# A change to a kernel

A Trainium2 kernel in raw Bass. Each change is traced through the code before it is run; then its result is given, and at the end why.

## The inputs

From the reference program:

~~~python
kernel_name = 'mk_early_fusion_embed_d2_tok_img768_r4_28ceae'
~~~

The reference program's inputs, by name, type and shape:

~~~text
x: float32 [32, 3, 96, 96]
x_txt: int32 [32, 128]
mask_BS_i2_0: int32 [32, 128]
L0_tok_W_repr: float32 [5, 3]
L0_tok_b_repr: float32 [5]
L0_tok_W_proj: float32 [5, 192, 256]
L0_tok_b_proj: float32 [5, 192]
L0_txt_token_table: float32 [8000, 192]
L0_txt_segm_table: float32 [3, 192]
L0_attn_Wqkv: float32 [576, 192]
L0_attn_Wproj: float32 [192, 192]
L0_attn_Wv: float32 [16, 256]
L0_attn_bv: float32 [16]
L0_ffn_gate_weight: float32 [8, 192]
L0_ffn_w1: float32 [8, 192, 768]
L0_ffn_b1: float32 [8, 768]
L0_ffn_w2: float32 [8, 768, 192]
L0_ffn_b2: float32 [8, 192]
L1_attn_Wq: float32 [192, 192]
L1_attn_bq: float32 [192]
L1_attn_Wk: float32 [192, 192]
L1_attn_bk: float32 [192]
L1_attn_Wv: float32 [192, 192]
L1_attn_bv: float32 [192]
L1_attn_Wo: float32 [192, 192]
L1_attn_bo: float32 [192]
L1_attn_rel_emb: float32 [65, 16]
L1_ffn_gate_w: float32 [8, 192]
L1_ffn_gate_b: float32 [8]
L1_ffn_W1: float32 [8, 192, 192]
L1_ffn_B1: float32 [8, 192]
L1_ffn_W3: float32 [8, 192, 192]
L1_ffn_B3: float32 [8, 192]
L1_ffn_W2: float32 [8, 96, 192]
L1_ffn_B2: float32 [8, 192]
L1_ffn_Ws1: float32 [192, 192]
L1_ffn_Bs1: float32 [192]
L1_ffn_Ws3: float32 [192, 192]
L1_ffn_Bs3: float32 [192]
L1_ffn_Ws2: float32 [96, 192]
L1_ffn_Bs2: float32 [192]
~~~

## The kernel

This version passes the check below. Parts that the changes do not touch are left out, as marked.

~~~python
from contextlib import ExitStack
import numpy as np
import concourse.bass as bass
from concourse import mybir
F32 = mybir.dt.float32
I32 = mybir.dt.int32
BF16 = mybir.dt.bfloat16
ALU = mybir.AluOpType
ACT = mybir.ActivationFunctionType
AX = mybir.AxisListType.X
B = 32
NI = 36
NT = 128
T = NI + NT
S = B * T
# ... lines 16 to 27 left out
SETS = [(i * L, (i + 1) * L - 1) for L in (16, 32, 64, 128) for i in range(T // L)]
NS = len(SETS)
NC = NS + 1
NG = HG * NC
# ... lines 32 to 56 left out
def wait_reuse(eng, sem, value):
    if not (isinstance(value, int) and value <= 0):
        eng.wait_ge(sem, value)
# ... lines 60 to 62 left out
def build_attention0(nc, h_in, h_out, c):
    with ExitStack() as ctx:
        def sb(name, shape):
            return ctx.enter_context(nc.sbuf_tensor("a0_" + name, shape, F32))
        def ps(name, shape):
            return ctx.enter_context(nc.psum_tensor("a0_" + name, shape, F32))
        def sem(name):
            return nc.alloc_semaphore(name="a0_" + name)
# ... lines 71 to 73 left out
        ident = sb("ident", [128, 128])
# ... lines 75 to 130 left out
        p_c = p_q[0:GF, 0, 0:G * T].rearrange("p (g t) -> p g t", g=G)
# ... lines 132 to 174 left out
        consts = [(ident[:], c["ident"]), (wqkv[:], c["wqkv"]), (wproj[:], c["wproj"]),
# ... lines 176 to 323 left out
        def _(act):
            act.wait_ge(const_in, 16 * len(consts))
            def normalise(b, p):
                act.wait_ge(shift_ready, b + 1)
                wait_reuse(act, xt_done, b)
                for j in range(2):
                    i = nc.scalar.activation(xn[:, j, :], hb[:, j, :], ACT.Identity, bias=shift[:, j:j + 1],
                                             scale=rstd[:, j:j + 1])
# ... lines 332 to 336 left out
            def copy_qkv(i):
                def part(b, p):
# ... lines 339 to 370 left out
        def _(pe):
# ... lines 372 to 382 left out
            def project_in(i):
                def part(b, p):
# ... lines 385 to 394 left out
            def heads_out(b, p, r):
                g, odd = ROUNDS[r]
                wait_reuse(pe, outer_ready, NRD * b + r)
                for a in range(3):
                    for m in range(NM):
                        rows = slice(32 * m, 32 * m + 32)
# ... lines 401 to 418 left out
            def logits(b, p):
# ... lines 420 to 423 left out
                for j in range(2):
                    for g in range(G):
                        at = j * 228 + g * NG
# ... lines 427 to 475 left out
QB = 8
# ... lines 477 to 482 left out
QG = 3
NGR = -(-NSLOT // QG)
REL_W = T + (NQ - 1) * QB
FAR = 32
# ... lines 487 to 493 left out
def build_attention1(nc, h_in, h_out, c, slots):
    with ExitStack() as ctx:
        def sb(name, shape):
            return ctx.enter_context(nc.sbuf_tensor("a1_" + name, shape, F32))
        def ps(name, shape):
            return ctx.enter_context(nc.psum_tensor("a1_" + name, shape, F32))
        def sem(name):
            return nc.alloc_semaphore(name="a1_" + name)
        ident = sb("ident", [128, 128])
# ... lines 503 to 515 left out
        rel = sb("rel", [128, REL_W])
# ... lines 517 to 544 left out
        p_s = ps("p_s", [128, 2, 512])
        p_t = ps("p_t", [128, 2, 512])
        p_c = ps("p_c", [128, 512])
# ... lines 548 to 586 left out
        consts = [(ident[:], c["ident"]), (wqk[:], c["wqk"]), (wv[:], c["wv"]), (wo[:], c["wo"]),
# ... lines 588 to 653 left out
        def _(dve):
# ... lines 655 to 677 left out
            def block_queries(i):
                def part(b, p):
# ... lines 680 to 695 left out
            def copy_turned(k):
                def part(b, p):
# ... lines 698 to 704 left out
            def main(b, p, place):
                for k in range(NGR):
                    place((k, 0))
                    dve.wait_ge(scores_done, NGR * b + k + 1)
                    n, rows = len(slots_of(k)), slots_of(k)[-1][1]
# ... lines 710 to 741 left out
        def _(act):
# ... lines 743 to 760 left out
            def copy_turned(k):
                def part(b, p):
# ... lines 763 to 769 left out
            def main(b, p, place):
                for k in range(NGR):
                    act.wait_ge(ntop_ready, NGR * b + k + 1)
                    wait_reuse(act, turned, NGR * b + k - 2)
                    for sl, rows in slots_of(k):
                        at = QG * k + sl
# ... lines 776 to 783 left out
        def _(pe):
# ... lines 785 to 802 left out
            def spread_queries(i):
                def part(b, p):
# ... lines 805 to 808 left out
                    for odd in range(2):
                        for k in range(2):
                            h = (4 * i + 2 * k + odd) % 8
                            rows = slice(h // 2 * 32, h // 2 * 32 + 32)
# ... lines 813 to 825 left out
            def turn(k):
                def part(b, p):
# ... lines 828 to 836 left out
            def main(b, p, place):
                def scores(k):
# ... lines 839 to 851 left out
                    for sl, j, n, quad in tiles_of(k):
                        left = n >= NRIGHT
                        lo, hi = (QB * n - FAR, T) if left else (0, QB * n + QB + FAR)
                        at = REL_W - T - QB * n
# ... lines 856 to 894 left out
NTILE = S // 128
CH = 4
NCH = NTILE // CH
E0 = 8
# ... lines 899 to 903 left out
PC = 256
NCHK = -(-(KEPT + 8 * (PC - 1) - PC + 1) // PC)
MAX_CH = -(-S // PC)
SLOTS = NCHK * PC // 128
SL = 6
ROUND = 1.5 * 2 ** 23
def in_pairs(eng, step):
    for p in range(2):
        step(p, p)
    with eng.Fori(1, NTILE // 2) as pair:
        for p in range(2):
            step(pair * 2 + p, p)
    step(NTILE - 1, 0)
@stage
def build_norm(nc, pre, h_in, ident_in, gate_in, t, n_gate, order, more):
    with ExitStack() as ctx:
        def sb(name, shape):
            return ctx.enter_context(nc.sbuf_tensor(pre + name, shape, F32))
        def sem(name):
            return nc.alloc_semaphore(name=pre + name)
        h, xt, logits, ident = t["h"], t.get("xt"), t["logits"], t["ident"]
# ... lines 925 to 936 left out
        loaded = sem("loaded")
# ... lines 938 to 954 left out
        def _(sp):
# ... lines 956 to 959 left out
            sp.dma_start(wg[:], gate_in).then_inc(loaded, 16)
            sp.dma_start(ident[:], ident_in).then_inc(loaded, 16)
# ... lines 962 to 972 left out
        def _(dve):
# ... lines 974 to 979 left out
            nc.vector.tensor_tensor(gap[:], stats[:, :, 1], stats[:, :, 4], ALU.subtract).then_inc(vec, 1)
# ... lines 981 to 988 left out
            for i in range(NTILE):
                nc.vector.tensor_scalar(t["rows"][:, i, 0:D], h[:, i, :], mean[:, i:i + 1], rstd[:, i:i + 1],
                                        ALU.subtract, ALU.mult).then_inc(xn_ready, 1)
# ... lines 992 to 1003 left out
        def _(pe):
            pe.wait_ge(loaded, 32)
# ... lines 1006 to 1027 left out
def expert_softmax(nc, dve, vec, at, exp_done, logits, shifted, stat, n):
    wide = [128, NTILE, n]
    nc.vector.tensor_reduce(stat[:], logits[:], AX, ALU.max).then_inc(vec, 1)
    dve.wait_ge(vec, at + 1)
# ... lines 1032 to 1034 left out
    nc.vector.reduce_sum(stat[:], shifted[:], AX).then_inc(vec, 1)
    dve.wait_ge(vec, at + 3)
    nc.vector.reciprocal(stat[:], stat[:]).then_inc(vec, 1)
    dve.wait_ge(vec, at + 4)
    nc.vector.tensor_tensor(logits[:], shifted[:], stat[:].unsqueeze(2).broadcast_to(wide), ALU.mult
                            ).then_inc(vec, 1)
    dve.wait_ge(vec, at + 5)
    return at + 5
@stage
def build_gate0(nc, c, t):
    with ExitStack() as ctx:
        def sb(name, shape, dt=F32):
            return ctx.enter_context(nc.sbuf_tensor("g0_" + name, shape, dt))
        def sem(name):
            return nc.alloc_semaphore(name="g0_" + name)
# ... lines 1050 to 1058 left out
        before = sb("before", [128, E0 * NTILE])
# ... lines 1060 to 1069 left out
        p_c = ctx.enter_context(nc.psum_tensor("g0_p_c", [128, 512], F32))
        p_r = ctx.enter_context(nc.psum_tensor("g0_p_r", [128, 512], F32))
        p_t = ctx.enter_context(nc.psum_tensor("g0_p_t", [128, 512], F32))
        loaded = sem("loaded")
# ... lines 1074 to 1087 left out
        def _(sp):
            for dst, src in ((bits[:], c["bits"]), (bits_f[:], c["bits_f"]), (ones[:], c["ones"]),
                             (lower[:], c["lower"])):
                sp.dma_start(dst, src).then_inc(loaded, 16)
# ... lines 1092 to 1096 left out
        def _(dve):
            dve.wait_ge(loaded, 64)
            at = expert_softmax(nc, dve, vec, 0, exp_done, logits, shifted, stat, E0)
            nc.vector.tensor_copy(score[:], logits[:].rearrange("p t e -> p e t")).then_inc(vec, 1)
            nc.vector.memset(found[:], 0).then_inc(vec, 1)
            dve.wait_ge(vec, at + 2)
            with dve.Fori(0, NP) as i:
# ... lines 1104 to 1114 left out
                nc.vector.tensor_reduce(kept[:], fits[:], AX, ALU.max).then_inc(kept_ready, 1)
# ... lines 1116 to 1123 left out
            nc.vector.tensor_scalar(room[:], p_c[:, 3:4], -1.0, float(KEPT), ALU.mult, ALU.add).then_inc(vec, 1)
            nc.vector.tensor_copy(tie_rank[:], p_t[:, 0:E0 * NTILE]).then_inc(vec, 1)
            dve.wait_ge(vec, at + 4)
            nc.vector.tensor_tensor_scan(before[:], ones[:, 0:1].broadcast_to([128, E0 * NTILE]), tie_rank[:], 0.0,
                                         ALU.mult, ALU.add).then_inc(vec, 1)
            dve.wait_ge(vec, at + 5)
            nc.vector.tensor_tensor(before[:], before[:], tie_rank[:], ALU.subtract).then_inc(vec, 1)
            dve.wait_ge(vec, at + 6)
            nc.vector.tensor_tensor(tie_rank[:], p_r[:, 0:E0 * NTILE], before[:], ALU.add).then_inc(vec, 1)
            dve.wait_ge(vec, at + 7)
            nc.vector.scalar_tensor_tensor(before[:], tie_rank[:], room[:], ties[:].rearrange("p e t -> p (e t)"),
                                           ALU.is_lt, ALU.mult).then_inc(vec, 1)
            dve.wait_ge(vec, at + 8)
            nc.vector.tensor_tensor(above[:], above[:], before[:].rearrange("p (e t) -> p e t", e=E0), ALU.add
                                    ).then_inc(vec, 1)
            dve.wait_ge(vec, at + 9)
# ... lines 1140 to 1142 left out
        def _(pe):
            pe.wait_ge(loaded, 64)
            with pe.Fori(0, NP) as i:
                pe.wait_ge(counted, i + 1)
                nc.tensor.matmul(p_c[:, 0:3], ones[:], count[:], start=True, stop=True).then_inc(summed, 1)
# ... lines 1148 to 1151 left out
            nc.tensor.matmul(p_t[:, 0:E0 * NTILE], ones[:], flat, start=True, stop=True).then_inc(ranks_done, 1)
@stage
def build_gate1(nc, c, t):
    with ExitStack() as ctx:
        def sb(name, shape, dt=F32):
            return ctx.enter_context(nc.sbuf_tensor("g1_" + name, shape, dt))
        def sem(name):
            return nc.alloc_semaphore(name="g1_" + name)
        E, GR, ET, FAR_OFF = E1 - 1, (E1 - 1) // 2, (E1 - 1) * NTILE, 65536.0
        logits, sel, slot, rows, late = t["logits"], t["sel"], t["slot"], t["rows"], t["late"]
# ... lines 1162 to 1168 left out
        earlier = sb("earlier", [128, GR, GR])
# ... lines 1170 to 1175 left out
        hot = [sb(f"hot{k}", [128, NTILE, E]) for k in range(2)]
        lower = sb("lower", [128, 128])
        iota = sb("iota", [128, 128])
# ... lines 1179 to 1182 left out
        before = sb("before", [128, E, NTILE])
# ... lines 1184 to 1187 left out
        base = sb("base", [128, E])
        pos = sb("pos", [128, E, NTILE])
# ... lines 1190 to 1192 left out
        last = sb("last", [128, NTILE])
        over = sb("over", [128, NCH1, E - 1])
        chunk_f = sb("chunk_f", [128, NCH1])
        p_r = ctx.enter_context(nc.psum_tensor("g1_p_r", [128, 512], F32))
        p_t = ctx.enter_context(nc.psum_tensor("g1_p_t", [128, 512], F32))
        loaded = sem("loaded")
        table_in = sem("table_in")
        ones_ready = sem("ones_ready")
        sel_ready = sem("sel_ready")
# ... lines 1202 to 1206 left out
        def _(sp):
            sp.dma_start(bias[:], c["gate_b"].broadcast_to([128, E])).then_inc(loaded, 16)
            sp.dma_start(earlier[:], c["earlier"]).then_inc(loaded, 16)
            sp.dma_start(number[:], c["number"].broadcast_to([128, E])).then_inc(loaded, 16)
# ... lines 1211 to 1217 left out
        def _(pe):
            pe.wait_ge(table_in, 64)
            pe.wait_ge(ones_ready, 1)
            pe.wait_ge(sel_ready, 1)
            flat = sel[:].rearrange("p e t -> p (e t)")
            nc.tensor.matmul(p_t[:, 0:ET], ones[:], flat, start=True, stop=True)
            nc.tensor.matmul(p_r[:, 0:ET], lower[:], flat, start=True, stop=True).then_inc(counted, 1)
# ... lines 1225 to 1229 left out
        def _(dve):
            steps = [0]
            def link(ins):
                steps[0] += 1
                ins.then_inc(vec, 1)
                dve.wait_ge(vec, steps[0])
# ... lines 1236 to 1238 left out
            def ranks(x, n, out):
                a = better[:].rearrange("p t i j -> p t (i j)")[:, :, 0:n * n].rearrange("p t (i j) -> p t i j", i=n)
                q = equal[:].rearrange("p t i j -> p t (i j)")[:, :, 0:n * n].rearrange("p t (i j) -> p t i j", i=n)
                for i in range(n):
                    mine = x[:, :, i:i + 1].broadcast_to([128, NTILE, n])
                    nc.vector.tensor_tensor(a[:, :, i, :], x, mine, ALU.is_gt).then_inc(vec, 1)
                    nc.vector.tensor_tensor(q[:, :, i, :], x, mine, ALU.is_equal).then_inc(vec, 1)
# ... lines 1246 to 1255 left out
            dve.wait_ge(loaded, 48)
# ... lines 1257 to 1275 left out
            nc.vector.tensor_tensor(sel[:].rearrange("p e t -> p t e"), hot[0][:], hot[1][:], ALU.add
                                    ).then_inc(sel_ready, 1)
            dve.wait_ge(table_in, 64)
            dve.wait_ge(sel_ready, 1)
# ... lines 1280 to 1285 left out
                                         starts[:].unsqueeze(1).broadcast_to([128, E, NTILE]), ALU.is_gt))
            link(nc.vector.tensor_tensor_scan(flat, ones[:, 0:1].broadcast_to([128, ET]), tot[:], 0.0,
                                              ALU.mult, ALU.add))
            side(nc.vector.reduce_sum(n_ch[:], above[:], AX))
            link(nc.vector.tensor_tensor(flat, flat, tot[:], ALU.subtract))
            side(nc.vector.tensor_tensor_scan(end_ch[:], ones[:, 0:E], n_ch[:], 0.0, ALU.mult, ALU.add))
            link(nc.vector.tensor_tensor(pos[:], p_r[:, 0:ET].rearrange("p (e t) -> p e t", e=E), before[:], ALU.add))
            link(nc.vector.tensor_tensor(base[:], end_ch[:], n_ch[:], ALU.subtract))
            side(nc.vector.tensor_tensor(over[:], iota[:, 0:NCH1].unsqueeze(2).broadcast_to([128, NCH1, E - 1]),
                                         end_ch[:, 0:E - 1].unsqueeze(1).broadcast_to([128, NCH1, E - 1]), ALU.is_ge))
            link(nc.vector.scalar_tensor_tensor(base[:], base[:], 128.0, before[:, :, 0], ALU.mult, ALU.subtract))
            link(nc.vector.tensor_tensor(pos[:], pos[:], base[:].unsqueeze(2).broadcast_to([128, E, NTILE]), ALU.add))
            side(nc.vector.scalar_tensor_tensor(low[:], pos[:], -FAR_OFF, sel[:], ALU.add, ALU.mult))
            link(nc.vector.tensor_tensor(high[:], pos[:], sel[:], ALU.mult))
            side(nc.vector.tensor_reduce(first[:], low[:].rearrange("p e t -> p t e"), AX, ALU.min))
            link(nc.vector.tensor_reduce(last[:], high[:].rearrange("p e t -> p t e"), AX, ALU.max))
            side(nc.vector.tensor_scalar(slot[:, 0, :], first[:], FAR_OFF, None, ALU.add))
            side(nc.vector.tensor_copy(slot[:, 1, :], last[:]))
            side(nc.vector.tensor_tensor(low[:], low[:], first[:].unsqueeze(1).broadcast_to([128, E, NTILE]),
                                         ALU.is_equal))
            link(nc.vector.tensor_tensor(high[:], high[:], last[:].unsqueeze(1).broadcast_to([128, E, NTILE]),
                                         ALU.is_equal))
            side(nc.vector.tensor_tensor(low[:], low[:], prob, ALU.mult))
            link(nc.vector.tensor_tensor(high[:], high[:], prob, ALU.mult))
            side(nc.vector.reduce_sum(rows[:, :, D], low[:].rearrange("p e t -> p t e"), AX))
            side(nc.vector.reduce_sum(late[:, :, 0], high[:].rearrange("p e t -> p t e"), AX))
            side(nc.vector.tensor_copy(rows[:, :, D + 1], dest[:, 0, :]))
            side(nc.vector.tensor_copy(late[:, :, 1], dest[:, 1, :]))
# ... lines 1314 to 1374 stand in the diff
                sp.dma_start(dst, src).then_inc(loaded, 16)
            sp.dma_start(rows[0:S, :].rearrange("(t p) f -> p t f", p=128), t["rows"][:]).then_inc(stored, 16)
            sp.dma_start(h_out[0:S, :].rearrange("(t p) f -> p t f", p=128), t["h"][:]).then_inc(stored, 16)
            sp.wait_ge(cleared, 2)
            sp.dma_start(rows[S:S + 256, :].rearrange("(t p) f -> p t f", p=128), zeros[:, :, 0:rows.shape[1]]
                         ).then_inc(stored, 16)
            sp.dma_start(h_out[S:S + 256, :].rearrange("(t p) f -> p t f", p=128), zeros[:, :, 0:D]
                         ).then_inc(stored, 16)
            sp.wait_ge(stored, 64)
        @block.gpsimd
# ... lines 1385 to 1390 stand in the diff
            def link(ins):
                steps[0] += 1
                ins.then_inc(vec, 1)
                dve.wait_ge(vec, steps[0])
            nc.vector.tensor_scalar(sel[:], gate[:, :, 0:E].rearrange("p t e -> p e t"), 0.0, None, ALU.is_gt
# ... lines 1396 to 1436 stand in the diff
            for at, n in ((2, GF), (3, w2_rows)):
# ... lines 1438 to 1470 stand in the diff
            pe.wait_ge(cleared, 2)
            pe.wait_ge(sel_ready, 1)
# ... lines 1473 to 1488 stand in the diff
def in_rounds(eng, step):
    for s in range(SL):
        step(0, s)
    with eng.Fori(1, NCHK // SL - 1) as i:
        for s in range(SL):
            step(i, s)
    for s in range(SL):
        step(NCHK // SL - 1, s)
@stage
def build_sparse0(nc, c, t, rows, h_out):
    with ExitStack() as ctx:
        def sb(name, shape, dt=F32):
            return ctx.enter_context(nc.sbuf_tensor("s0_" + name, shape, dt))
        def sem(name):
            return nc.alloc_semaphore(name="s0_" + name)
        NR = 3
        B1, B2 = M0 * D, M0 * D + M0
        RW = rows.shape[1]
        table, chosen = t["table"], t["chosen"]
        w1_rows, w2_rows = c["w1"], c["w2"]
        at = [sb(f"at{s}", [128, 4], I32) for s in range(SL)]
        x = [[sb(f"x{s}{a}", [128, RW]) for a in range(2)] for s in range(SL)]
        w1 = [sb(f"w1{s}", [GF, G * H0]) for s in range(SL)]
        w2 = [sb(f"w2{s}", [128, B2 + D]) for s in range(SL)]
        xt = [sb(f"xt{s}", [GF, G, PC]) for s in range(2)]
        hid = [sb(f"hid{k}", [128, PC]) for k in range(NR)]
        one = sb("one", [128, 1])
# ... lines 1516 to 1542 left out
        def _(pool):
# ... lines 1544 to 1562 left out
            def step(i, s):
                ch = SL * i + s
                pool.wait_ge(y_ready, ch + 1)
                wait_reuse(pool, scattered, 32 * ch)
                carry(1, ch)
                for a in range(2):
                    nc.gpsimd.indirect_dma_start(h_out[:, :],
                                                 bass.IndirectOffsetOnAxis(ap=at[s][:, a:a + 1], axis=0),
                                                 y[s][a][:], None, compute_op=ALU.add).then_inc(scattered, 16)
                nxt = ahead(i, s, SL - 1)
                if nxt:
                    gather(*nxt)
# ... lines 1575 to 1579 left out
        def _(dve):
# ... lines 1581 to 1587 left out
            def step(i, s):
                ch = SL * i + s
                dve.wait_ge(x_in[s], 32 * i + 32)
                for a in range(2):
                    nc.vector.tensor_tensor(picked[:, a, :], x[s][a][:, D:D + E0],
                                            chosen[:, bass.ds(ch, 1), :].rearrange("p a e -> p (a e)"), ALU.mult
                                            ).then_inc(picked_ready, 1)
                dve.wait_ge(picked_ready, 2 * ch + 2)
                nc.vector.reduce_sum(gate_s[s][:], picked[:], AX).then_inc(gate_ready, 1)
                nxt = ahead(i, s, 1)
                if nxt:
                    copy_xt(*nxt)
                dve.wait_ge(gate_ready, ch + 1)
                dve.wait_ge(second_done, M0 * ch + M0)
                wait_reuse(dve, y_ready, ch)
                nc.vector.tensor_tensor(with_b2[:], p_y[:, s % 2, 0:2 * D].rearrange("p (a f) -> p a f", a=2),
                                        w2[s][:, B2:B2 + D].unsqueeze(1).broadcast_to([128, 2, D]), ALU.add
                                        ).then_inc(b2_added, 1)
                dve.wait_ge(b2_added, ch + 1)
                for a in range(2):
                    v = nc.vector.tensor_scalar(y[s][a][:], with_b2[:, a, :], gate_s[s][:, a:a + 1], None,
                                                ALU.mult)
                v.then_inc(y_ready, 1)
                nxt = ahead(i, s, SL - 1)
                if nxt:
                    indices(*nxt)
# ... lines 1614 to 1618 left out
        def _(act):
            def step(i, s):
                ch = SL * i + s
                act.wait_ge(w2_in[s], 16 * i + 16)
                for k in range(M0):
                    act.wait_ge(first_done, M0 * ch + k + 1)
                    wait_reuse(act, second_done, M0 * ch + k - NR + 1)
                    nc.scalar.activation(hid[k % NR][:], p_h[:, k % 2, 0:PC], ACT.Gelu_apprx_tanh,
                                         bias=w2[s][:, B1 + k:B1 + k + 1]).then_inc(gelu_done, 1)
            in_rounds(act, step)
        @block.tensor
        def _(pe):
# ... lines 1631 to 1648 left out
            def second(i, s, k):
# ... lines 1650 to 1654 left out
                for a in range(2):
                    mm = nc.tensor.matmul(p_y[:, s % 2, a * D:(a + 1) * D], hid[k % NR][:, a * 128:(a + 1) * 128],
                                          w2[s][:, k * D:(k + 1) * D], start=(k == 0 and a == 0), stop=(k == M0 - 1),
                                          skip_group_check=True)
                mm.then_inc(second_done, 1)
            def step(i, s):
                nxt = ahead(i, s, 1)
                for k in range(M0):
                    if k + 1 < M0:
                        first(i, s, k + 1)
                    elif nxt:
                        first(*nxt, 0)
                    second(i, s, k)
                    if k == 2 and nxt:
                        turn(*nxt)
# ... lines 1670 to 1673 left out
def build_shared(nc, c, t, slots):
    with ExitStack() as ctx:
        def sb(name, shape):
            return ctx.enter_context(nc.sbuf_tensor("sh_" + name, shape, F32))
        def sem(name):
            return nc.alloc_semaphore(name="sh_" + name)
# ... lines 1680 to 1682 left out
        xt, h, rows, slot, late = t["xt"], t["h"], t["rows"], t["slot"], t["late"]
# ... lines 1684 to 1716 left out
        def _(pool):
            nc.gpsimd.memset(act_t[I1:I1 + 1, :], 1.0).then_inc(one_ready, 1)
            def place(k):
                for i in range(NTILE):
                    nc.gpsimd.indirect_dma_start(slots[:, :], bass.IndirectOffsetOnAxis(ap=slot[:, k, i:i + 1], axis=0),
                                                 rows[:, i, :], None).then_inc(placed, 16)
# ... lines 1723 to 1725 left out
            nc.gpsimd.tensor_copy(rows[:, :, D:D + 2], late[:]).then_inc(late_ready, 1)
# ... lines 1727 to 1729 left out
        def _(act):
            act.wait_ge(w_in, 48)
            def step(i, n):
                w = n * 128
                act.wait_ge(h3_done, i + 1)
                wait_reuse(act, prod_ready, 2 * i)
                for o in range(2):
                    nc.scalar.activation(h3[:, o, 0:w], p_h[0:I1, 2 + o, 0:w], ACT.Identity,
                                         bias=b13[:, 2 + o:3 + o]).then_inc(h3_copied, 1)
                act.wait_ge(xg_ready, i + 1)
                wait_reuse(act, act_ready, i)
                nc.scalar.activation(sg[:, 0:w], xg[:, 0:w], ACT.Sigmoid, scale=ALPHA).then_inc(sg_ready, 1)
# ... lines 1742 to 1744 left out
        def _(dve):
            dve.wait_ge(w_in, 48)
            def step(i, n):
                w = n * 128
                dve.wait_ge(h1_done, i + 1)
                dve.wait_ge(h3_copied, 2 * i + 2)
                for o in range(2):
                    nc.vector.scalar_tensor_tensor(prod[:, o, 0:w], p_h[0:I1, o, 0:w], b13[:, o:o + 1],
                                                   h3[:, o, 0:w], ALU.add, ALU.mult).then_inc(prod_ready, 1)
                dve.wait_ge(prod_ready, 2 * i + 2)
                wait_reuse(dve, sg_ready, i)
                nc.vector.tensor_scalar(xg[:, 0:w], prod[:, 0, 0:w], LIMIT, None, ALU.min).then_inc(xg_ready, 1)
                nc.vector.tensor_scalar(xl[:, 0:w], prod[:, 1, 0:w], -LIMIT, LIMIT, ALU.max, ALU.min
                                        ).then_inc(xl_ready, 1)
                dve.wait_ge(xl_ready, i + 1)
                dve.wait_ge(xg_ready, i + 1)
                nc.vector.scalar_tensor_tensor(lin[:, 0:w], xl[:, 0:w], 1.0, xg[:, 0:w], ALU.add, ALU.mult
                                               ).then_inc(lin_ready, 1)
                dve.wait_ge(lin_ready, i + 1)
                dve.wait_ge(sg_ready, i + 1)
                wait_reuse(dve, second_done, i)
                nc.vector.tensor_tensor(act_t[0:I1, 0:w], lin[:, 0:w], sg[:, 0:w], ALU.mult).then_inc(act_ready, 1)
                dve.wait_ge(second_done, i + 1)
                for a in range(n):
                    at = h[:, i * CH + a, :]
                    v = nc.vector.tensor_tensor(at, at, p_y[:, a // 2, (a % 2) * D:(a % 2 + 1) * D], ALU.add)
                v.then_inc(added, 1)
# ... lines 1772 to 1802 left out
def build_sparse1(nc, c, t, slots, picked, h_out):
    with ExitStack() as ctx:
        def sb(name, shape, dt=F32):
            return ctx.enter_context(nc.sbuf_tensor("s1_" + name, shape, dt))
        def sem(name):
            return nc.alloc_semaphore(name="s1_" + name)
# ... lines 1809 to 1812 left out
        ident, h, w13, w2, expert = t["ident"], t["h"], t["w13"], t["w2"], t["expert"]
# ... lines 1814 to 1879 left out
        def _(pool):
# ... lines 1881 to 1892 left out
            for n, i in enumerate(by_pool):
                part = parts[i]
# ... lines 1895 to 1901 left out
        def _(dve):
# ... lines 1903 to 1926 left out
            for n, i in enumerate(by_dve):
                part = parts[i]
# ... lines 1929 to 1935 left out
        def _(act):
            def copy_xt(ch):
                act.wait_ge(turned, ch + 1)
                wait_reuse(act, first_done, ch - 1)
                nc.scalar.copy(xt[ch % 2][0:GF, :, :, :], p_x[0:GF, :, :, :]).then_inc(xt_copied, 1)
            def scale(ch):
# ... lines 1942 to 1945 left out
                for a in range(2):
                    v = nc.scalar.activation(y[ch % NY][a][:], p_y[:, ch % 2, a * D:(a + 1) * D], ACT.Copy,
                                             scale=gate[:, ch, a:a + 1])
# ... lines 1949 to 1952 left out
            for ch in range(NPAIR):
                act.wait_ge(first_done, ch + 1)
                wait_reuse(act, prod_ready, ch)
                nc.scalar.copy(h3[:], p_h[:, ch % 2, :, 2 * I1:4 * I1]).then_inc(h3_copied, 1)
                act.wait_ge(xg_ready, ch + 1)
                wait_reuse(act, hid_ready, ch)
                nc.scalar.activation(sg[:], xg[:], ACT.Sigmoid, scale=ALPHA).then_inc(sg_ready, 1)
# ... lines 1960 to 1970 left out
        def _(pe):
# ... lines 1972 to 1999 left out
            def second(ch):
                pe.wait_ge(hid_copied, ch + 1)
                wait_reuse(pe, y_ready, ch - 1)
                for a in range(2):
                    mm = nc.tensor.matmul(p_y[:, ch % 2, a * D:(a + 1) * D], hid_t[ch % 2][:, a, :],
                                          w2[:, bass.ds(owner[ch, a] * D, D)], start=True, stop=True)
                mm.then_inc(second_done, 1)
            turn(0)
            turn(1)
            first(0)
            for ch in range(NPAIR):
                if ch + 2 < NPAIR:
                    turn(ch + 2)
                if ch + 1 < NPAIR:
                    first(ch + 1)
                turn_hidden(ch)
                if ch >= 1:
                    second(ch - 1)
            second(NPAIR - 1)
def build_moe0(nc, h_in, h_out, c):
    n_gate = 8
    rows = nc.dram_tensor("rows0", (S + 256, D + E0), F32, kind="Internal").ap()
    with ExitStack() as ctx:
        def sb(name, shape, dt=F32):
            return ctx.enter_context(nc.sbuf_tensor(f"f0_{name}", shape, dt))
        t = {"ident": sb("ident", [128, 128]), "table": sb("table", [128, NCHK, 4], I32),
             "chosen": sb("chosen", [128, NCHK, 8])}
        with ExitStack() as routing:
            def sb(name, shape):
                return routing.enter_context(nc.sbuf_tensor(f"f0_{name}", shape, F32))
            t.update(h=sb("h", [128, NTILE, D]), logits=sb("logits", [128, NTILE, n_gate]),
                     rows=sb("rows", [128, NTILE, D + E0]))
# ... lines 2032 to 2038 stand in the diff
    picked = nc.dram_tensor("picked", (2 * S + NCH1 * 128, D), F32, kind="Internal").ap()
    with ExitStack() as ctx:
        def sb(name, shape, dt=F32):
            return ctx.enter_context(nc.sbuf_tensor(f"f1_{name}", shape, dt))
        t = {"ident": sb("ident", [128, 128]), "expert": sb("expert", [128, NCH1], I32),
             "w13": sb("w13", [GF + 1, G, E * 4 * I1]), "w2": sb("w2", [I1 + 1, E * D]),
             "h": sb("h", [128, NTILE, D])}
        with ExitStack() as routing:
            def sb(name, shape, dt=F32):
                return routing.enter_context(nc.sbuf_tensor(f"f1_{name}", shape, dt))
            t.update(xt=sb("xt", [GF, G, S]), logits=sb("logits", [128, NTILE, E]),
                     rows=sb("rows", [128, NTILE, D + 2]), sel=sb("sel", [128, E, NTILE]),
                     slot=sb("slot", [128, 2, NTILE], I32), late=sb("late", [128, NTILE, 2]))
            build_norm(nc, "n1_", h_in, c["ident"], c["gate_w"], t, E, "(p t) f -> p t f",
                       [(t["w13"][k].rearrange("p g w -> p (g w)"), c["w13"][k].rearrange("p g e w -> p (g e w)"))
                        for k in (slice(0, GF), slice(GF, GF + 1))]
                       + [(t["w2"][k], c["w2"][k].rearrange("p e f -> p (e f)"))
                          for k in (slice(0, I1), slice(I1, I1 + 1))])
            build_gate1(nc, c, t)
            build_shared(nc, c, t, slots)
        build_sparse1(nc, c, t, slots, picked, h_out)
CIN = 3
PP = 256
R = 5
VOCAB = 8000
NSEG = 3
KI = CIN * PP // 128
# ... lines 2066 to 2069 left out
def build_embed(nc, h_out, c, token_table):
    with ExitStack() as ctx:
        def sb(name, shape, dt=F32):
            return ctx.enter_context(nc.sbuf_tensor("em_" + name, shape, dt))
        def sem(name):
            return nc.alloc_semaphore(name="em_" + name)
# ... lines 2076 to 2082 left out
        pos = sb("pos", [NT, D])
# ... lines 2084 to 2112 left out
        def _(sp):
# ... lines 2114 to 2120 left out
            sp.dma_start(pos[:], c["pos"]).then_inc(pos_in, 16)
# ... lines 2122 to 2197 left out
        def _(act):
            for i, (b0, nb) in enumerate(IT):
# ... lines 2200 to 2202 left out
                nc.scalar.copy(img[i % 2][0:nb * NI, :], p_i[0:nb * NI, i % 2, 0:D]).then_inc(image_copied, 1)
# ... lines 2204 to 2221 left out
def layout(x):
    c = {}
    f32 = np.float32
    ident = np.eye(128, dtype=f32)
# ... lines 2226 to 2258 left out
    last = np.array([r for _, r in SETS] + [-1])
# ... lines 2260 to 2339 left out
~~~

## The check

Each version is built for the chip and then run in the instruction-level simulator with its race detector on. The run must end, and the outputs must be finite and agree with the reference within bounds. A version can fail by a data race, a semaphore race, a deadlock, NaN or inf, wrong values, a read of memory that it has not written, or a refusal by the build. The simulator fills memory that was never written with NaN and refuses most reads of bytes that still belong to an earlier tile. The race detector takes semaphore waits and drains, with what follows from them, as order. Queue order serves between TensorE's matmuls and transposes, except in the row-tile case below; on another engine it does not order a compute instruction's write after an earlier compute instruction's read, whatever the distance. It also counts as data races, when nothing orders them, two engines on one PSUM bank and 32-partition quadrant, reads included; two matmuls from different row tiles of one tiling mode into one bank and quadrant; and two Pool instructions in which different Q7 cores both read or both write the same 16 partitions, the cores being counted from each operand's start partition. A wait on an engine's compute instruction covers its earlier compute instructions. Most reads of SBUF or PSUM bytes last written under another tensor's name are refused, padding included.

## Change 1, to the kernel above

~~~diff
--- before.py
+++ after.py
@@ -1314,61 +1314,77 @@
             link(nc.vector.reduce_sum(chunk_f[:], over[:], AX))
             link(nc.vector.tensor_copy(t["expert"][:], chunk_f[:]))
 @stage
-def build_dispatch(nc, pre, w2_rows, picks, c, t, h_out, rows):
+def build_dispatch(nc, pre, w2_rows, c, t, h_out, rows):
     with ExitStack() as ctx:
         def sb(name, shape, dt=F32):
             return ctx.enter_context(nc.sbuf_tensor(pre + name, shape, dt))
+        def ps(name, shape):
+            return ctx.enter_context(nc.psum_tensor(pre + name, shape, F32))
         def sem(name):
             return nc.alloc_semaphore(name=pre + name)
-        E, ET = 8, 8 * NTILE
+        E, ET, HB = 8, 8 * NTILE, 3
+        NPC = -(-2 * ET // 128)
         gate, table, chosen = t["gate"], t["table"], t["chosen"]
         lower = sb("lower", [128, 128])
         iota = sb("iota", [128, 128])
+        iota_b = sb("iota_b", [128, 128], BF16)
         part = sb("part", [128, 2])
         dummy = sb("dummy", [128, SLOTS])
         starts = sb("starts", [128, MAX_CH])
         ones = sb("ones", [128, 128])
         zeros = sb("zeros", [128, 2, D + 9])
         sel = sb("sel", [128, E, NTILE])
+        numbered = sb("numbered", [128, E, NTILE])
         tot = sb("tot", [128, ET])
         before = sb("before", [128, E, NTILE])
+        rank = sb("rank", [128, 2, E, NTILE])
+        near = sb("near", [128, 2, E, NTILE])
+        rel = sb("rel", [128, E, NTILE])
+        lo = sb("lo", [128, NTILE, E, 2], BF16)
+        val = sb("val", [128, NTILE, E, 2], BF16)
+        hot = [sb(f"hot{p}", [128, E, 128], BF16) for p in range(HB)]
         cnt = sb("cnt", [128, E])
         above = sb("above", [128, E, MAX_CH])
         n_ch = sb("n_ch", [128, E])
         end_ch = sb("end_ch", [128, E])
         base = sb("base", [128, E])
-        pos = sb("pos", [128, E, NTILE])
-        near = sb("near", [128, E, NTILE])
-        lo = sb("lo", [128, NTILE, picks])
-        hi = sb("hi", [128, NTILE, picks])
-        lo_all = sb("lo_all", [128, E, NTILE])
-        earlier = sb("earlier", [128, E, NTILE])
-        this = sb("this", [128, E, NTILE])
-        term = sb("term", [128, E, NTILE])
-        kth_hi = sb("kth_hi", [128, NTILE])
+        slot = sb("slot", [128, E, NTILE, 2])
+        slot_t = sb("slot_t", [128, NPC])
+        to_slot = sb("to_slot", [128, NPC, SLOTS])
+        tile_at = sb("tile_at", [128, E, NTILE, 2])
+        piece = sb("piece", [128, E, NTILE, 2])
+        piece_t = sb("piece_t", [128, NPC, 128])
         over = sb("over", [128, NCHK, E - 1])
         ch_expert = sb("ch_expert", [128, NCHK])
-        lo_hot = [sb(f"lo_hot{p}", [128, picks, 128], BF16) for p in range(2)]
-        hi_hot = [sb(f"hi_hot{p}", [128, picks, SLOTS], BF16) for p in range(2)]
-        hi_val = [sb(f"hi_val{p}", [128, picks, 2, SLOTS], BF16) for p in range(2)]
-        listed_s = sb("listed_s", [128, 2, SLOTS])
+        listed_s = sb("listed_s", [128, SLOTS])
         token = sb("token", [128, SLOTS])
-        p_r = ctx.enter_context(nc.psum_tensor(pre + "p_r", [128, 512], F32))
-        p_t = ctx.enter_context(nc.psum_tensor(pre + "p_t", [128, 512], F32))
-        p_s = ctx.enter_context(nc.psum_tensor(pre + "p_s", [128, 512], F32))
+        p_r = ps("p_r", [128, 512])
+        p_t = ps("p_t", [128, 512])
+        p_c = ps("p_c", [128, 2, 512])
+        p_pt = ps("p_pt", [128, 2, 512])
+        p_st = ps("p_st", [128, 512])
+        p_s = ps("p_s", [128, 512])
         loaded = sem("loaded")
         cleared = sem("cleared")
         stored = sem("stored")
         vec = sem("vec")
+        tiles_numbered = sem("tiles_numbered")
         sel_ready = sem("sel_ready")
         counted = sem("counted")
-        lo_ready = sem("lo_ready")
-        hi_ready = sem("hi_ready")
-        val_ready = sem("val_ready")
+        hot_ready = sem("hot_ready")
+        cut = sem("cut")
+        slot_ready = sem("slot_ready")
+        slot_turned = sem("slot_turned")
+        piece_ready = sem("piece_ready")
+        piece_turned = sem("piece_turned")
+        piece_copied = sem("piece_copied")
+        to_slot_ready = sem("to_slot_ready")
         listed = sem("listed")
         consts = [(lower[:], c["lower"]), (iota[:], c["iota"]), (part[:], c["part"]), (dummy[:], c["dummy"]),
                   (starts[:], c["starts"])]
         block = ctx.enter_context(nc.Block())
+        def cols(k):
+            return slice(128 * k, min(128 * k + 128, 2 * ET))
         @block.sync
         def _(sp):
             for dst, src in consts:
@@ -1385,6 +1401,9 @@
         def _(pool):
             nc.gpsimd.memset(ones[:], 1.0).then_inc(cleared, 1)
             nc.gpsimd.memset(zeros[:], 0.0).then_inc(cleared, 1)
+            pool.wait_ge(loaded, 16 * len(consts))
+            nc.gpsimd.tensor_copy(tile_at[:], iota[:, 0:NTILE].unsqueeze(1).unsqueeze(3).broadcast_to(
+                [128, E, NTILE, 2])).then_inc(tiles_numbered, 1)
         @block.vector
         def _(dve):
             steps = [0]
@@ -1396,41 +1415,60 @@
                                     ).then_inc(sel_ready, 1)
             dve.wait_ge(loaded, 16 * len(consts))
             dve.wait_ge(cleared, 2)
+            dve.wait_ge(sel_ready, 1)
+            nc.vector.tensor_copy(iota_b[:], iota[:])
+            nc.vector.tensor_scalar(numbered[:], sel[:], part[:, 1:2], None, ALU.mult)
             dve.wait_ge(counted, 1)
             link(nc.vector.tensor_copy(tot[:], p_t[:, 0:ET]))
             flat = before[:].rearrange("p e t -> p (e t)")
             link(nc.vector.tensor_tensor_scan(flat, ones[:, 0:1].broadcast_to([128, ET]), tot[:], 0.0,
                                               ALU.mult, ALU.add))
             link(nc.vector.tensor_tensor(flat, flat, tot[:], ALU.subtract))
+            link(nc.vector.tensor_tensor(rank[:, 1], before[:], before[:, :, 0:1].broadcast_to([128, E, NTILE]),
+                                         ALU.subtract))
+            link(nc.vector.tensor_tensor(rank[:, 0], p_r[:, 0:ET].rearrange("p (e t) -> p e t", e=E), rank[:, 1],
+                                         ALU.add))
+            link(nc.vector.tensor_scalar(near[:], rank[:], 1.0 / 128, -63.5 / 128, ALU.mult, ALU.add))
+            link(nc.vector.tensor_scalar(near[:], near[:], ROUND, None, ALU.add))
+            link(nc.vector.tensor_scalar(near[:], near[:], -ROUND, None, ALU.add))
+            for a in range(2):
+                nc.vector.scalar_tensor_tensor(lo[:, :, :, a].rearrange("p t e -> p e t"), near[:, 0], -128.0,
+                                               rank[:, 0], ALU.mult, ALU.add)
+            link(nc.vector.tensor_tensor(rel[:], near[:, 0], near[:, 1], ALU.subtract))
+            for r in range(2):
+                link(nc.vector.scalar_tensor_tensor(val[:, :, :, r].rearrange("p t e -> p e t"), rel[:], float(r),
+                                                    numbered[:], ALU.is_equal, ALU.mult))
+            for i in range(NTILE):
+                wait_reuse(dve, cut, i - HB + 1)
+                four = [128, E, 64, 2]
+                nc.vector.tensor_tensor(
+                    hot[i % HB][:].rearrange("p e (b a) -> p e b a", a=2),
+                    iota_b[:].rearrange("p (b a) -> p b a", a=2).unsqueeze(1).broadcast_to(four),
+                    lo[:, i].unsqueeze(2).broadcast_to(four), ALU.is_equal).then_inc(hot_ready, 1)
             link(nc.vector.reduce_sum(cnt[:], tot[:].rearrange("p (e t) -> p e t", e=E), AX))
             link(nc.vector.tensor_tensor(above[:], cnt[:].unsqueeze(2).broadcast_to([128, E, MAX_CH]),
                                          starts[:].unsqueeze(1).broadcast_to([128, E, MAX_CH]), ALU.is_gt))
             link(nc.vector.reduce_sum(n_ch[:], above[:], AX))
             link(nc.vector.tensor_tensor_scan(end_ch[:], ones[:, 0:E], n_ch[:], 0.0, ALU.mult, ALU.add))
             link(nc.vector.tensor_tensor(base[:], end_ch[:], n_ch[:], ALU.subtract))
-            link(nc.vector.scalar_tensor_tensor(base[:], base[:], float(PC), before[:, :, 0], ALU.mult, ALU.subtract))
-            link(nc.vector.tensor_tensor(pos[:], p_r[:, 0:ET].rearrange("p (e t) -> p e t", e=E), before[:], ALU.add))
-            link(nc.vector.tensor_tensor(pos[:], pos[:], base[:].unsqueeze(2).broadcast_to([128, E, NTILE]), ALU.add))
-            link(nc.vector.tensor_scalar(near[:], pos[:], 1.0 / 128, -63.5 / 128, ALU.mult, ALU.add))
-            link(nc.vector.tensor_scalar(near[:], near[:], ROUND, None, ALU.add))
-            link(nc.vector.tensor_scalar(near[:], near[:], -ROUND, None, ALU.add))
-            link(nc.vector.scalar_tensor_tensor(lo_all[:], near[:], -128.0, pos[:], ALU.mult, ALU.add))
-            if picks == E:
-                link(nc.vector.tensor_copy(lo[:].rearrange("p t e -> p e t"), lo_all[:]))
-                link(nc.vector.scalar_tensor_tensor(near[:], sel[:], -1000.0, near[:], ALU.mult, ALU.add))
-                link(nc.vector.tensor_scalar(hi[:].rearrange("p t e -> p e t"), near[:], 1000.0, None, ALU.add))
-            else:
-                link(nc.vector.memset(earlier[:, 0, :], 0.0))
-                for e in range(1, E):
-                    link(nc.vector.tensor_tensor(earlier[:, e, :], earlier[:, e - 1, :], sel[:, e - 1, :], ALU.add))
-                link(nc.vector.tensor_scalar(near[:], near[:], -1000.0, None, ALU.add))
-                for k in range(picks):
-                    link(nc.vector.scalar_tensor_tensor(this[:], earlier[:], float(k), sel[:], ALU.is_equal, ALU.mult))
-                    link(nc.vector.tensor_tensor(term[:], this[:], lo_all[:], ALU.mult))
-                    link(nc.vector.reduce_sum(lo[:, :, k], term[:].rearrange("p e t -> p t e"), AX))
-                    link(nc.vector.tensor_tensor(term[:], this[:], near[:], ALU.mult))
-                    link(nc.vector.reduce_sum(kth_hi[:], term[:].rearrange("p e t -> p t e"), AX))
-                    link(nc.vector.tensor_scalar(hi[:, :, k], kth_hi[:], 1000.0, None, ALU.add))
+            link(nc.vector.tensor_scalar(base[:], base[:], float(PC // 128), None, ALU.mult))
+            for r in range(2):
+                nc.vector.scalar_tensor_tensor(slot[:, :, :, r], near[:, 1], float(r),
+                                               base[:].unsqueeze(2).broadcast_to([128, E, NTILE]), ALU.add, ALU.add
+                                               ).then_inc(slot_ready, 1)
+            dve.wait_ge(slot_turned, 1)
+            link(nc.vector.tensor_copy(slot_t[:], p_st[:, 0:NPC]))
+            many = [128, NPC, SLOTS]
+            nc.vector.tensor_tensor(to_slot[:], iota[:, 0:SLOTS].unsqueeze(1).broadcast_to(many),
+                                    slot_t[:].unsqueeze(2).broadcast_to(many), ALU.is_equal).then_inc(to_slot_ready, 1)
+            dve.wait_ge(cut, NTILE)
+            dve.wait_ge(tiles_numbered, 1)
+            for v in range(2):
+                at = slice(v * E // 2, (v + 1) * E // 2)
+                flat_at, flat_piece = (x[:, at].rearrange("p e t a -> p (e t a)") for x in (tile_at, piece))
+                link(nc.vector.scalar_tensor_tensor(flat_at, p_c[:, v, 0:ET], 0.0, flat_at, ALU.is_gt, ALU.mult))
+                nc.vector.scalar_tensor_tensor(flat_piece, flat_at, 128.0, p_c[:, v, 0:ET], ALU.mult, ALU.add
+                                               ).then_inc(piece_ready, 1)
             link(nc.vector.tensor_tensor(over[:], iota[:, 0:NCHK].unsqueeze(2).broadcast_to([128, NCHK, E - 1]),
                                          end_ch[:, 0:E - 1].unsqueeze(1).broadcast_to([128, NCHK, E - 1]), ALU.is_ge))
             link(nc.vector.reduce_sum(ch_expert[:], over[:], AX))
@@ -1438,33 +1476,20 @@
                 link(nc.vector.tensor_scalar(table[:, :, at], ch_expert[:], float(n), part[:, 0:1], ALU.mult, ALU.add))
             link(nc.vector.tensor_tensor(chosen[:], ch_expert[:].unsqueeze(2).broadcast_to([128, NCHK, E]),
                                          iota[:, 0:E].unsqueeze(1).broadcast_to([128, NCHK, E]), ALU.is_equal))
-            def step(i, p):
-                wait_reuse(dve, listed, i - 1)
-                for hot, x, n, ready in ((hi_hot, hi, SLOTS, hi_ready), (lo_hot, lo, 128, lo_ready)):
-                    nc.vector.tensor_tensor(
-                        hot[p][:], iota[:, 0:n].unsqueeze(1).broadcast_to([128, picks, n]),
-                        x[:, bass.ds(i, 1), :].rearrange("p a e -> p (a e)").unsqueeze(2).broadcast_to([128, picks, n]),
-                        ALU.is_equal).then_inc(ready, 1)
-            in_pairs(dve, step)
-            dve.wait_ge(listed, NTILE)
-            link(nc.vector.tensor_copy(listed_s[:], p_s[:, 0:2 * SLOTS].rearrange("p (v s) -> p v s", v=2)))
-            link(nc.vector.scalar_tensor_tensor(token[:], listed_s[:, 1, :], 128.0, listed_s[:, 0, :],
-                                                ALU.mult, ALU.add))
-            link(nc.vector.scalar_tensor_tensor(token[:], token[:], -1.0, dummy[:], ALU.add, ALU.subtract))
-            link(nc.vector.scalar_tensor_tensor(token[:], listed_s[:, 0, :], 0.0, token[:], ALU.is_gt, ALU.mult))
+            dve.wait_ge(listed, 1)
+            link(nc.vector.tensor_copy(listed_s[:], p_s[:, 0:SLOTS]))
+            link(nc.vector.scalar_tensor_tensor(token[:], listed_s[:], -1.0, dummy[:], ALU.add, ALU.subtract))
+            link(nc.vector.scalar_tensor_tensor(token[:], listed_s[:], 0.0, token[:], ALU.is_gt, ALU.mult))
             link(nc.vector.tensor_tensor(table[:, :, 0:2], token[:].rearrange("p (c a) -> p c a", a=2),
                                          dummy[:].rearrange("p (c a) -> p c a", a=2), ALU.add))
         @block.scalar
         def _(act):
-            act.wait_ge(loaded, 16 * len(consts))
-            def step(i, p):
-                act.wait_ge(hi_ready, i + 1)
-                wait_reuse(act, listed, i - 1)
-                nc.scalar.activation(hi_val[p][:, :, 0, :], hi_hot[p][:], ACT.Copy, scale=part[:, 1:2]
-                                     ).then_inc(val_ready, 1)
-                nc.scalar.activation(hi_val[p][:, :, 1, :], hi_hot[p][:], ACT.Copy, scale=iota[:, bass.ds(i, 1)]
-                                     ).then_inc(val_ready, 1)
-            in_pairs(act, step)
+            act.wait_ge(piece_turned, 1)
+            last = 2 * ET - 128 * (NPC - 1)
+            nc.scalar.copy(piece_t[:, 0:4, :], p_pt[:, 0, :].rearrange("p (k m) -> p k m", k=4)
+                           ).then_inc(piece_copied, 1)
+            nc.scalar.copy(piece_t[:, 4, :], p_pt[:, 1, 0:128]).then_inc(piece_copied, 1)
+            nc.scalar.copy(piece_t[0:last, 5, :], p_pt[0:last, 1, 128:256]).then_inc(piece_copied, 1)
         @block.tensor
         def _(pe):
             pe.wait_ge(loaded, 16 * len(consts))
@@ -1473,16 +1498,34 @@
             flat = sel[:].rearrange("p e t -> p (e t)")
             nc.tensor.matmul(p_r[:, 0:ET], lower[:], flat, start=True, stop=True)
             nc.tensor.matmul(p_t[:, 0:ET], ones[:], flat, start=True, stop=True).then_inc(counted, 1)
-            def step(i, p):
-                pe.wait_ge(lo_ready, i + 1)
-                pe.wait_ge(val_ready, 2 * i + 2)
-                for k in range(picks):
-                    mm = nc.tensor.matmul(p_s[:, 0:2 * SLOTS], lo_hot[p][:, k, :],
-                                          hi_val[p][:, k, :, :].rearrange("p v s -> p (v s)"),
-                                          start=(isinstance(i, int) and i == 0 and k == 0),
-                                          stop=(isinstance(i, int) and i == NTILE - 1 and k == picks - 1))
-                mm.then_inc(listed, 1)
-            in_pairs(pe, step)
+            for i in range(NTILE):
+                pe.wait_ge(hot_ready, i + 1)
+                for e in range(E):
+                    at = (e % 4 * NTILE + i) * 2
+                    mm = nc.tensor.matmul(p_c[:, e // 4, at:at + 2], hot[i % HB][:, e, :], val[:, i, e, :],
+                                          start=True, stop=True, skip_group_check=True)
+                mm.then_inc(cut, 1)
+            pe.wait_ge(slot_ready, 2)
+            flat_slot = slot[:].rearrange("p e t a -> p (e t a)")
+            for k in range(NPC):
+                n = cols(k).stop - cols(k).start
+                mm = nc.tensor.matmul(p_st[0:n, k:k + 1], flat_slot[:, cols(k)], t["ident"][:, 0:1],
+                                      start=True, stop=True, skip_group_check=True)
+            mm.then_inc(slot_turned, 1)
+            flat_piece = piece[:].rearrange("p e t a -> p (e t a)")
+            pe.wait_ge(piece_ready, 2)
+            for k in range(NPC):
+                n = cols(k).stop - cols(k).start
+                mm = nc.tensor.transpose(p_pt[0:n, k // 4, k % 4 * 128:k % 4 * 128 + 128], flat_piece[:, cols(k)],
+                                         t["ident"][:])
+            mm.then_inc(piece_turned, 1)
+            pe.wait_ge(to_slot_ready, 1)
+            pe.wait_ge(piece_copied, 3)
+            for k in range(NPC):
+                n = cols(k).stop - cols(k).start
+                mm = nc.tensor.matmul(p_s[:, 0:SLOTS], piece_t[0:n, k, :], to_slot[0:n, k, :],
+                                      start=(k == 0), stop=(k == NPC - 1))
+            mm.then_inc(listed, 1)
 def ahead(i, s, n):
     i, s = i + (s + n) // SL, (s + n) % SL
     return None if isinstance(i, int) and SL * i + s >= NCHK else (i, s)
@@ -2032,7 +2075,7 @@
             t["gate"] = t["rows"][:, :, D:D + E0]
             build_norm(nc, "n0_", h_in, c["ident"], c["gate_w"], t, n_gate, "(t p) f -> p t f", [])
             build_gate0(nc, c, t)
-            build_dispatch(nc, "d0_", 128, E0, c, t, h_out, rows)
+            build_dispatch(nc, "d0_", 128, c, t, h_out, rows)
         build_sparse0(nc, c, t, rows, h_out)
 def build_moe1(nc, h_in, h_out, c, slots):
     E = E1 - 1
~~~

### Trace

1. Hunks in order.
- Hunk 1: drops `picks`. Adds SBUF `iota_b`, `numbered`, `rank`, `near`, `rel`, `lo`, `val`, `hot[0..2]`, `slot`, `slot_t`, `to_slot`, `tile_at`, `piece`, `piece_t`. Adds PSUM `p_c`, `p_pt`, `p_st`, ten new semaphores and `cols(k)`.
- Hunk 2: Pool fills `tile_at` and increments `tiles_numbered`.
- Hunk 3: VectorE computes ranks, `lo`, `val`, the `hot` loop, `slot`, `slot_t`, `to_slot` and `piece`.
- Hunk 4: the pair loops go. VectorE reads `p_s` after `listed >= 1`. ScalarE copies `p_pt` into `piece_t`.
- Hunk 5: TensorE cuts into `p_c`, turns `slot` into `p_st` and `piece` into `p_pt`, and sums into `p_s`.
- Hunk 6: the call site drops `E0`.

2. Numbers. T = 164, S = 5248, NTILE = 41, ET = 328, 2·ET = 656, NPC = 6. `cols(5)` is 640:656, so n = 16, and ScalarE's `last` = 656 − 640 = 16 agrees. KEPT is left out, so SLOTS = 2·NCHK is not known. The passing code already sliced `iota[:, 0:n]` with n = SLOTS, which bounds SLOTS at 128.

3. PSUM space. `p_r` 1, `p_t` 1, `p_c` 2, `p_pt` 2, `p_st` 1 and `p_s` 1 make 8 banks, or 16384 bytes per partition. The Trainium skill's page "PSUM — Partial Sum Buffer" gives 8 banks of 2 KiB per partition, so the fit is exact. The printed part of `build_moe0` holds no PSUM tensors, and gate0's PSUM tensors sit in its own ExitStack. The SBUF total cannot be formed without D and KEPT.

4. `p_c` writes. `at = (e % 4 * NTILE + i) * 2`.
- i = 0, e = 0 gives bank 0, columns 0:2.
- i = 20, e = 5 gives bank 1, columns 122:124.
- i = 40, e = 7 gives bank 1, columns 326:328.

All of 0:328 in both banks is written on 128 partitions. Each matmul has `start=True` and nothing accumulates, so clearing bits leaves the earlier columns' data intact. VectorE reads `p_c[:, v, 0:ET]` only after `dve.wait_ge(cut, NTILE)`. The layout (e t a) of half v matches `x[:, at]`, 4·41·2 = 328.

5. The `hot` ring. VectorE waits `cut >= i − 2` before writing `hot[i % 3]`. Trips 0 to 2 need no wait. Trip 3 waits `cut >= 1`, the matmuls of tile 0, and trip 40 waits 38, the matmuls of tile 37. TensorE waits `hot_ready >= i + 1` and raises `cut` to i + 1, so no cycle forms. That wait also covers the earlier VectorE writes of `val`.

6. Unlinked VectorE writes. Does any reader lack a wait?
- `iota_b` and `numbered` carry no increment, but `link(tensor_copy(tot, ...))` follows and its wait covers both.
- `numbered` reads `sel` after `dve.wait_ge(sel_ready, 1)`.
- The two `lo` writes touch a = 0 and a = 1, which are disjoint 2-byte elements. `link(... rel ...)` covers them before `hot` reads `lo`.
- `slot[..., r]` is read only by TensorE, after `slot_ready >= 2`.
- `tile_at` is rewritten in place after `tiles_numbered >= 1`, then linked before `flat_piece` reads it. The v = 1 half is disjoint from the v = 0 half.

Each `link` adds one to `vec` and waits for that exact count.

7. `p_st` and `slot_t`. Which bytes of `p_st` does TensorE write?
`mm = nc.tensor.matmul(p_st[0:n, k:k + 1], flat_slot[:, cols(k)], t["ident"][:, 0:1], ...)`
- k = 0 to 4: n = 128, columns 0 to 4, partitions 0:128.
- k = 5: n = 16, column 5, partitions 0:16 only.

The reader is `link(nc.vector.tensor_copy(slot_t[:], p_st[:, 0:NPC]))`, which takes columns 0:6 on all 128 partitions. It is ordered by `dve.wait_ge(slot_turned, 1)`, but it reaches `p_st[16:128, 5]`. `p_st` is a new name, and no memset, copy or other matmul in the diff writes it. The PSUM page says `start` clears bits over the bank and leaves unwritten bytes holding their old data. So 112 partitions × 4 bytes are read without a write under this name.

8. What those bytes hold. `p_st` is the seventh of eight banks allocated here, and it is one of the eight in any placement. Earlier stages use PSUM widely: `build_attention1` alone prints five banks, and its other PSUM lines are left out. Either column 5 was last written under another tensor's name, and the check refuses that read, or it was never written, and the check counts the read as one of unwritten memory. This read occurs on every schedule.

9. Would the value matter further on? `to_slot[:]` is built from all of `slot_t` with `is_equal`, which gives 0 or 1. The final matmul uses `to_slot[0:n, k, :]`, rows 0:16 for k = 5. The bad rows therefore never reach `p_s`, and the outputs would be unaffected. The fault lies in the read itself.

10. `p_pt` and `piece_t`. The transposes write k = 0 to 3 into bank 0 columns 0:512, k = 4 into bank 1 columns 0:128, and k = 5 into bank 1 columns 128:256 on partitions 0:16. ScalarE waits `piece_turned >= 1`, and its third copy reads `p_pt[0:last, 1, 128:256]`, exactly the written rows. The matmul reads `piece_t[0:16, 5]` after `piece_copied >= 3`. This ragged piece is sliced, unlike the one in step 7.

11. The `p_s` group. Six matmuls write 128 partitions, and only k = 0 starts. Five contract over 128 rows and the last over 16 rows from partition 0, so all begin at array row 0. VectorE reads after `listed >= 1`, raised on the last matmul. The Trainium skill's page "TensorE: Matmul & The Clock Gate" states that matmuls finish in program order. VectorE's reads of `p_c` and `p_st` touch banks that TensorE has finished with.

12. Pool. The `tensor_copy` follows two memsets on other tensors and reads `iota` after `loaded`. Both operands start at partition 0, so each core keeps its own 16 partitions. The free pattern is [E, NTILE, 2], with three free dimensions.

13. Values. `near` is floor(rank/128): rank 0 gives −0.496, which rounds to 0; rank 127 gives 0.496, also 0; rank 128 gives 0.504, which rounds to 1. `lo` lies in 0..127 and `val` is at most 128 if `part[:, 1]` is p + 1, and both are exact in bf16. Unselected tokens have `numbered` = 0. `piece` is at most 40·128 + 128 in fp32. An r = 1 piece that spills into the next expert's slot is all zeros. `listed_s − 1` gives the token index, matching the old formula.

14. Removed waits. `lo_ready`, `hi_ready` and `val_ready` leave with their producers and consumers. ScalarE drops its `loaded` wait and no longer reads a constant.

15. Weighing. The semaphores balance, the banks fit exactly, and the arithmetic agrees with the old path. One fault is certain on every schedule: the copy `slot_t[:] <- p_st[:, 0:NPC]` reads `p_st[16:128, 5]`, which this stage never writes. A build refusal over SBUF space or an operand form would come earlier, but no printed line shows one. The forecast is a refused read of unwritten or stale PSUM at that copy.

Verdict before the run: it reads memory that it has not written, or goes out of bounds (chance of passing: 9 in 100).

### Result

The version read memory that it had not written, or went out of bounds.

~~~text
RuntimeError: Attempt to read data for psum tensor d0_p_st (id: 16) accessed memory that's potentially conflicting with
  - a0_p_v (line 68, 
~~~

## Trying a fix

Steps 7 and 8 found it: `d0_p_st` (id 16) is read at `p_st[16:128, 5]`. Line 68 is the `psum_tensor` line of `build_attention0`, the owner of `a0_p_v`; the message is cut there. Copy and compare must both stop at row 16.

~~~diff
--- before.py
+++ after.py
@@ -1458,8 +1458,14 @@
                                                ).then_inc(slot_ready, 1)
             dve.wait_ge(slot_turned, 1)
-            link(nc.vector.tensor_copy(slot_t[:], p_st[:, 0:NPC]))
-            many = [128, NPC, SLOTS]
-            nc.vector.tensor_tensor(to_slot[:], iota[:, 0:SLOTS].unsqueeze(1).broadcast_to(many),
-                                    slot_t[:].unsqueeze(2).broadcast_to(many), ALU.is_equal).then_inc(to_slot_ready, 1)
+            full = NPC - 1
+            last = 2 * ET - 128 * full
+            link(nc.vector.tensor_copy(slot_t[:, 0:full], p_st[:, 0:full]))
+            link(nc.vector.tensor_copy(slot_t[0:last, full:NPC], p_st[0:last, full:NPC]))
+            many = [128, full, SLOTS]
+            nc.vector.tensor_tensor(to_slot[:, 0:full, :], iota[:, 0:SLOTS].unsqueeze(1).broadcast_to(many),
+                                    slot_t[:, 0:full].unsqueeze(2).broadcast_to(many), ALU.is_equal)
+            nc.vector.tensor_tensor(to_slot[0:last, full, :], iota[0:last, 0:SLOTS],
+                                    slot_t[0:last, full:NPC].broadcast_to([last, SLOTS]), ALU.is_equal
+                                    ).then_inc(to_slot_ready, 1)
             dve.wait_ge(cut, NTILE)
             dve.wait_ge(tiles_numbered, 1)
~~~

The copies now read columns 0:5 on 128 partitions and column 5 on rows 0:16, exactly what the six matmuls wrote. The compare reads only copied rows of `slot_t`, and the last matmul already takes `to_slot[0:16, 5, :]`. Each `link` keeps its own count; the single `to_slot_ready` increment follows both compares. No space is added. The remaining risk is a fault after this point that the refused read hid, such as in `p_c` or `p_pt`. Chance of passing: 85 in 100.

The patched version passed the check.

The run confirms that no second refusal lay behind the first; the patched version was not run on a chip. The patch cures the fault: neither the copy nor the compare now reads a row that was not written. It costs one more copy and one more compare on VectorE and gives up no part of the change. The ragged copy of `p_pt` was already sliced, so no other printed place needs mending.

## Why change 1 failed

The check's own rule decides: most reads of bytes last written under another tensor's name are refused, this copy's among them, even where the value is never used. Before the change, the PSUM ranges that `build_dispatch` read had been written by matmuls on all 128 partitions, so no ragged piece existed. On a chip, by the Trainium skill's page "PSUM — Partial Sum Buffer", the stale bytes stay readable; a chip run of the failing version: not run.

The trace in hindsight. Step 7 decided it by setting the 16-row write of column 5 against the 128-row copy. Step 1 miscounts: the diff adds nine semaphores, not ten, and `near` and `lo` are reshaped rather than new. Step 8 names `build_attention1` as an earlier stage, but no printed line gives the order of the stages, and the message names a tensor of `build_attention0`. Neither slip touches the verdict.

The message points to the first branch of step 8's alternative: a conflict with another tensor, rather than memory that was never written. The run reached the simulator, so the build accepted the eight banks of step 3, the SBUF total and the operand forms left open in step 15. The patched version keeps the lines checked in steps 4 to 6 and 10 to 13, and its pass agrees with them.

Left-out lines carried steps 2 (KEPT), 3 (SBUF), 8 (earlier PSUM tensors) and 13 (contents of `part[:, 1]`).

To carry over. When a loop writes `p[0:n, k]` with a shorter last piece, compare each later read's partition and column range with what every trip wrote, and follow the short piece into the tensors derived from that read.
